# A change to a kernel

A Trainium2 kernel in raw Bass. Each change is traced through the code before it is run; then its result is given, and at the end why.

## The inputs

The reference program's inputs, by name, type and shape:

~~~text
x: float32 [8, 112, 256]
ctx_1024: float32 [8, 375, 256]
mask_Bx1xSxS2_bk1: bool [8, 1, 112, 375]
g_xattn: float32 [1]
g_ffn: float32 [1]
L0_xattn_Wq: float32 [256, 256]
L0_xattn_bq: float32 [256]
L0_xattn_Wk: float32 [256, 256]
L0_xattn_bk: float32 [256]
L0_xattn_Wv: float32 [256, 256]
L0_xattn_bv: float32 [256]
L0_xattn_Wo: float32 [256, 256]
L0_xattn_bo: float32 [256]
L0_ffn_W1: float32 [256, 64]
L0_ffn_b1: float32 [64]
L0_ffn_W2: float32 [64, 8]
L0_ffn_b2: float32 [8]
L0_ffn_Wa: float32 [8, 256, 1024]
L0_ffn_Wb: float32 [8, 1024, 256]
~~~

## The kernel

This version passes the check below. Parts that the changes do not touch are left out, as marked.

~~~python
from contextlib import ExitStack
import concourse.bass as bass
from concourse import mybir
F32 = mybir.dt.float32
F16 = mybir.dt.float16
BF16 = mybir.dt.bfloat16
U8 = mybir.dt.uint8
U32 = mybir.dt.uint32
ALU = mybir.AluOpType
ACT = mybir.ActivationFunctionType
AX = mybir.AxisListType
B, SQ, D, SK = 8, 112, 256, 375
NH, HD = 16, 16
DT = D // 128
KC = 3
CK = SK // KC
PAIRS = NH // 2
COUPLES = PAIRS // 2
HP = PAIRS // 2
# ... lines 20 to 25 left out
WSCALE = 64.0
CHUNK = 1024
PART = 512
PARTS = 8
# ... lines 30 to 36 stand in the diff
MISC_BANKS, TAIL_BANKS = (4, 6, 7), (6, 7)
def parts_at(b, slot):
# ... lines 39 to 46 left out
def there(b):
    return 0 <= b < B
# ... lines 49 to 62 stand in the diff
    "X2T": lambda i: ("pooled_done", i + 1), "BO": lambda i: ("bo_ready", 1), "MX0": lambda i: ("ms_done", 2 * i + 1),
    "MX1": lambda i: ("ms_done", 2 * i + 2), "CX0": lambda i: ("cx0_done", i + 1),
    "CX1": lambda i: ("cx1_done", i + 1), "Q": lambda i: ("qlo_done", i + 1), "OT": lambda i: ("on_done", i + 1),
    "K0": lambda i: ("klo_done", 2 * i + 1), "K1": lambda i: ("klo_done", 2 * i + 2), "ON": lambda i: ("ot_done", i + 1),
    "OP": lambda i: ("yo_done", i + 1), "H": lambda i: ("h_act", i + 1), "L": lambda i: ("lg_done", i + 1),
    "W": lambda i: ("wbc_done", i + 1),
}
class Spare:
# ... lines 71 to 84 left out
    def full(self, name):
        return self.at[name] + 1
# ... lines 87 to 96 left out
class Steps:
    def __init__(self, eng, sem):
        self.eng, self.sem, self.n = eng, sem, 0
    def link(self, ins):
        ins.then_inc(self.sem, 1)
        self.n += 1
        self.eng.wait_ge(self.sem, self.n)
def need(eng, sem, n):
    if n > 0:
        eng.wait_ge(sem, n)
def flamingo_layer(nc, x, ctx, mask, g_xattn, g_ffn, Wq, bq, Wk, bk, Wv, bv, Wo, bo,
                   W1, b1, W2, b2, Wa, Wb, out):
    with ExitStack() as stack:
        def sb(name, shape, dt=F32):
            return stack.enter_context(nc.sbuf_tensor(name, shape, dt))
        def sem(name):
            return stack.enter_context(nc.semaphore(name))
        k_scr = nc.dram_tensor("k_scr", [B, DT, HD, 2, PAIRS, SK], F16).ap()
        q_scr = nc.dram_tensor("q_scr", [B, DT, 2, HD, PAIRS, SQ], F16).ap()
        r_scr = nc.dram_tensor("r_scr", [B, SQ, D], F32).ap()
# ... lines 117 to 124 left out
        bo_r = sb("bo_r", [128, D])
# ... lines 126 to 129 left out
        gates = sb("gates", [128, 2])
        tgate = sb("tgate", [128, 2])
# ... lines 132 to 138 stand in the diff
        ctxT = sb("ctxT", [128, DT, SK])
        k_hl = sb("k_hl", [128, DT, 2, SK], F16)
        q_hl = sb("q_hl", [128, DT, 2, SQ], F16)
        kst = sb("kst", [128, 2, PAIRS * SK], F16)
        qbd = sb("qbd", [128, 2, 2, PAIRS, SQ], F16)
# ... lines 144 to 159 stand in the diff
        mv = sb("mv", [SQ, 2])
        ve = sb("ve", [SQ, 1])
# ... lines 162 to 164 left out
        stat2 = sb("stat2", [SQ, 6])
        mv2 = sb("mv2", [SQ, 2])
        ve2 = sb("ve2", [SQ, 1])
        nm2 = sb("nm2", [SQ, 1])
        rstd2 = sb("rstd2", [SQ, 1])
        nmr2 = sb("nmr2", [SQ, 1])
# ... lines 171 to 188 left out
        kst_flat = kst[:].rearrange("p a f -> p (a f)")
        h_f = kst_flat[0:SQ, 0:2 * FF].bitcast(F32)
        ob = [kst_flat[0:SQ, 2 * FF + 2 * D * i:2 * FF + 2 * D * (i + 1)].bitcast(F32) for i in range(2)]
        rb = [xa[:], kst_flat[0:SQ, 2 * FF + 4 * D:2 * FF + 6 * D].bitcast(F32)]
        hT = stage[:].rearrange("p a f -> p (a f)")[:, 0:FT * SQ].bitcast(F16)
# ... lines 194 to 200 stand in the diff
                 "v_done xt_done pooled_done cx0_done cx1_done qhi_done qlo_done khi_done klo_done on_done ot_done yo_done "
                 "mask_ready ln1_var ln1_rstd xn_done ln2_var ln2_rstd x2_done x2hi_done x2lo_done res_done pool_chain dve_step "
                 "h_act lg_done nmx_done e_done idx_done wdiag_done wbc_done idx_loaded "
                 "g1_done gelu_done ht_full hthi_done htlo_done g2_done y_done r_loaded0 r_loaded1 x2b_loaded0 x2b_loaded1 out_written0 out_written1").split()
# ... lines 205 to 210 stand in the diff
        part_loaded = [s["part_loaded%d" % i] for i in range(RING // 2)]
        def tile(b, g, c):
            return (b * COUPLES + g) * KC + c
# ... lines 214 to 217 left out
        def spare_bank(name):
            return bank[:, spare.bank(name), :]
# ... lines 220 to 224 left out
        def full(eng, name):
            eng.wait_ge(s["misc_full"], spare.full(name))
        block = stack.enter_context(nc.Block())
        @block.sync
        def _(sp):
            def load_x(b):
                if there(b):
                    need(sp, s["xt_done"], b)
                    sp.dma_start(xa[:, :], x[b, :, :]).then_inc(s["x_loaded"], 16)
            def load_ctx(b):
# ... lines 235 to 241 stand in the diff
                    sp.dma_start(mask_s[:, :], mask[b, :, :]).then_inc(s["mask_loaded"], 16)
            def write_q(b):
                if there(b):
                    for a in range(2):
                        sp.wait_ge(s["qlo_done" if a else "qhi_done"], b + 1 if a else 2 * b + 2)
                        for t in range(DT):
                            sp.dma_start(q_scr[b, t, a, :, :, :].rearrange("i j f -> j i f"),
                                         q_hl[:, t, a, :]).then_inc(s["q_written"], 16)
            def write_k(b, t):
                if there(b):
                    sp.wait_ge(s["klo_done"], b * 2 + t + 1)
                    sp.dma_start(k_scr[b, t, :, :, :, :].rearrange("i a j f -> j i a f"),
                                 k_hl[:, t, :, :]).then_inc(k_written[t], 16)
            def read_q(b, h):
                if there(b):
                    sp.wait_ge(s["q_written"], b * 64 + 64)
# ... lines 258 to 260 left out
                    for e in range(2):
                        sp.dma_start(qbd[64 * e:64 * e + 64, b % 2, e, HP * h:HP * h + HP, :].rearrange("p j f -> p (j f)"),
                                     bass.AP(q_scr.tensor, (b * DT + e) * (HD * 2 * run) + HP * h * SQ,
                                             [[run, 2 * HD], [0, 2], [1, HP * SQ]])).then_inc(kq_in[b % 2][h], 16)
            def read_k(b, h):
                if there(b):
                    need(sp, s["pe_st"], tile(b - 2, 2 * h + 2, 0))
# ... lines 268 to 284 stand in the diff
                    sp.dma_start(x2_scr[b, :, :], x2T[:].rearrange("p a f -> p (a f)")).then_inc(s["x2_written"], 16)
            def load_r(b):
                sp.wait_ge(s["r_written"], b * 16 + 16)
                sp.dma_start(rb[b % 2], r_scr[b, :, :]).then_inc(r_loaded[b % 2], 16)
            def load_x2(b):
                sp.wait_ge(s["x2_written"], b * 16 + 16)
                sp.dma_start(x2b[:, b % 2, :], x2_scr[b, :, :]).then_inc(x2b_loaded[b % 2], 16)
            def store_index(g):
                sp.wait_ge(s["idx_done"], g + 1)
                b0, n = ROUTES[g]
                sp.dma_start(idx_row[:, b0 * TOPK:(b0 + n) * TOPK], pidx[g][0:n, 0:TOPK]).then_inc(s["idx_loaded"], 16)
            def store_out(b):
                sp.wait_ge(s["y_done"], b + 1)
                sp.dma_start(out[b, :, :], ob[b % 2]).then_inc(out_written[b % 2], 16)
            load_x(0)
            load_ctx(0)
            sp.dma_start(wqkvo[:, 2, :, :], view_w(Wv)).then_inc(s["wv_loaded"], 16)
            for b in range(-2, B):
# ... lines 303 to 318 stand in the diff
                    load_x2(0)
# ... lines 320 to 328 stand in the diff
            store_out(0)
            load_r(2)
            load_x2(2)
            store_r(B - 1)
            store_x2(B - 1)
# ... lines 334 to 340 left out
            for i in range(2):
                sp.wait_ge(out_written[i], 16 * (B // 2))
        @block.gpsimd
        def _(pool):
# ... lines 345 to 358 left out
            def scale_part(k):
                st = stage[:, k % RING, :]
                pool.wait_ge(part_loaded[k % RING // 2], 16 * (k // RING) + 16)
                g.tensor_scalar(st, st, WSCALE, 1.0, ALU.mult, ALU.mult).then_inc(s["scaled"], 1)
            def lo_part(k):
                pool.wait_ge(s["hi_done"], k + 1)
                g.tensor_tensor(part_dst(k, 1), stage[:, k % RING, :], part_dst(k, 0), ALU.subtract).then_inc(s["lo_done"], 1)
            def norm(ve_, nm_, rstd_, nmr_, ready, n, signal):
                pool.wait_ge(ready, n)
                chain.link(g.tensor_tensor(rstd_[:, :], ve_[:, :], half[0:SQ, :], ALU.pow))
                g.tensor_tensor(nmr_[:, :], nm_[:, :], rstd_[:, :], ALU.mult).then_inc(signal, 1)
            def norm1(b):
                if there(b):
                    norm(ve, nm, rstd, nmr, s["ln1_var"], b + 1, s["ln1_rstd"])
            def norm2(b):
                if there(b):
                    norm(ve2, nm2, rstd2, nmr2, s["ln2_var"], b + 1, s["ln2_rstd"])
# ... lines 376 to 383 stand in the diff
                            base=0, pattern=[[-1, 128]], channel_multiplier=1).then_inc(s["ident_ready"], 1)
            norm1(0)
            for k in range(0, RING, 2):
                load_parts(k)
            pool.wait_ge(s["ident_ready"], 1)
            chain.link(g.tensor_copy(ident_b[:, :], ident[0:SQ, 0:SQ]))
            chain.link(g.memset(one[:, :], 1.0))
            chain.link(g.memset(ms[:].rearrange("p a f -> p (a f)"), 0.0))
# ... lines 392 to 398 stand in the diff
            g.dma_start(bo_r[:, :], bass.AP(bo.tensor, 0, [[0, 128], [1, D]])).then_inc(s["const_loaded"], 16)
            g.dma_start(w1_s[:, :, :], W1.rearrange("(t p) n -> p t n", p=128)).then_inc(s["const_loaded"], 16)
            g.dma_start(w2_s[:, :], W2).then_inc(s["const_loaded"], 16)
            g.dma_start(b1_c[:, :], b1.rearrange("(p o) -> p o", o=1), allow_slow_non_contiguous=True).then_inc(s["const_loaded"], 16)
            g.dma_start(b2_r[:, :], bass.AP(b2.tensor, 0, [[0, B], [1, NZ]])).then_inc(s["const_loaded"], 16)
            for b in range(-2, B):
                for slot in range(4):
# ... lines 406 to 420 stand in the diff
        def _(act):
            a = nc.scalar
# ... lines 423 to 427 left out
            a.dma_start(gates[:, 0:1], bass.AP(g_xattn.tensor, 0, [[0, 128], [1, 1]])).then_inc(s["g_loaded"], 16)
            a.dma_start(gates[:, 1:2], bass.AP(g_ffn.tensor, 0, [[0, 128], [1, 1]])).then_inc(s["g_loaded"], 16)
            a.dma_start(wqkvo[:, 3, :, :], view_w(Wo)).then_inc(s["wo_loaded"], 16)
            def exp_tile(b, g, c):
                if there(b):
# ... lines 433 to 435 left out
                    a.activation(pT[:, t % PRING, :], bank[0:CK, ST_BANKS[t % len(ST_BANKS)], 0:QUAD], ACT.Exp).then_inc(s["act_exp"], 1)
            def o_copy(b):
                if there(b):
                    act.wait_ge(s["pe_pv"], b * COUPLES + COUPLES)
                    if b > 0:
                        full(act, ("OT", b - 1))
                    a.activation(o_sb[:, :], bank[:, O_BANK, 0:QUAD], ACT.Copy).then_inc(s["act_o"], 1)
            def xt_copy(b):
                if there(b):
                    name = ("XT", b)
                    full(act, name)
                    a.activation(tT[:, :], spare_bank(name)[:, 0:DT * SQ], ACT.Copy).then_inc(s["xt_done"], 1)
            def ot_copy(b):
                if there(b):
                    name = ("ON", b)
                    full(act, name)
                    a.activation(tT[:, :], spare_bank(name)[:, 0:DT * SQ], ACT.Copy).then_inc(s["ot_done"], 1)
            def x2_hi(b):
                if there(b):
                    name = ("X2T", b)
                    full(act, name)
                    need(act, s["x2_written"], b * 16)
                    a.activation(x2T[:, 0, :], spare_bank(name)[:, 0:DT * SQ], ACT.Copy).then_inc(s["x2hi_done"], 1)
            def mask_bias(b):
                if there(b):
                    act.wait_ge(s["mask_loaded"], b * 16 + 16)
                    need(act, s["dve_max"], s1_no(b - 1, 0, 0))
                    need(act, s["pe_st"], tile(b - 1, 0, 0))
                    a.activation(maskb[:, b % 2, 0:SK], mask_s[:, :], ACT.Copy, scale=MASKED).then_inc(s["mask_ready"], 1)
            def normed(b):
                if there(b):
                    act.wait_ge(s["ln1_rstd"], b + 1)
                    a.activation(xa[:, :], xa[:, :], ACT.Identity, bias=nmr[:, :], scale=rstd[:, :]).then_inc(s["xn_done"], 1)
# ... lines 469 to 476 stand in the diff
                    full(act, name)
                    c, n = ((0, 2), (2, 1))[half_]
                    at = (b % 2) * (KC * NH * VC) + c * (NH * VC)
                    a.activation(bass.AP(vp, at, [[2 * KC * NH * VC, CK], [VC, n * NH], [1, HD]]),
                                 spare_bank(name)[0:CK, 0:n * D].rearrange("p (h i) -> p h i", i=HD), ACT.Copy).then_inc(s["v_done"], 1)
            def tanh_gates():
                act.wait_ge(s["g_loaded"], 32)
                a.activation(tgate[:, :], gates[:, :], ACT.Tanh).then_inc(s["gates_ready"], 1)
                act.wait_ge(s["gates_ready"], 1)
                act.wait_ge(s["wo_loaded"], 16)
                wo = wqkvo[:, 3, :, :].rearrange("p t n -> p (t n)")
                a.activation(wo, wo, ACT.Copy, scale=tgate[:, 0:1]).then_inc(s["wo_scaled"], 1)
            def max_copy(b, h):
                if there(b):
# ... lines 491 to 497 stand in the diff
                    full(act, name)
                    a.activation(ctxT[:, 0, :], spare_bank(name)[:, 0:SK], ACT.Copy).then_inc(s["cx0_done"], 1)
            def q_hi(b):
                if there(b):
                    name = ("Q", b)
                    full(act, name)
                    need(act, s["q_written"], b * 64)
                    for t in range(DT):
                        a.activation(q_hl[:, t, 0, :], spare_bank(name)[:, t * SQ:(t + 1) * SQ], ACT.Identity,
                                     bias=bq_c[:, t:t + 1]).then_inc(s["qhi_done"], 1)
            def k_hi(b, t):
                if there(b):
# ... lines 510 to 512 left out
                    a.activation(k_hl[:, t, 0, :], spare_bank(name)[:, 0:SK], ACT.Identity, bias=bk_c[:, t:t + 1]).then_inc(s["khi_done"], 1)
            def w_hi(k):
                if 0 <= k < NPART:
                    act.wait_ge(s["scaled"], k + 1)
                    a.activation(part_dst(k, 0), stage[:, k % RING, :], ACT.Copy).then_inc(s["hi_done"], 1)
            def route_hidden(g):
                n = ROUTES[g][1]
                act.wait_ge(s["const_loaded"], 80)
                full(act, ("H", g))
                a.activation(h_s[:, 0:n], spare_bank(("H", g))[0:RH, 0:n], ACT.Tanh, bias=b1_c[:, :], scale=1.0 / SQ).then_inc(s["h_act"], 1)
            def route_exp(g):
                n = ROUTES[g][1]
                act.wait_ge(s["nmx_done"], g + 1)
                a.activation(ez[0:n, :], lg[0:n, :], ACT.Exp, bias=nmx[0:n, :], accum_out=zs[0:n, :]).then_inc(s["e_done"], 1)
# ... lines 527 to 529 left out
            a.activation(wq, wq, ACT.Copy, scale=HD ** -0.5).then_inc(s["wq_scaled"], 1)
            for b in range(-2, B):
# ... lines 532 to 535 left out
                exp_tile(b, 0, 2)
                mask_bias(n)
# ... lines 538 to 548 stand in the diff
                if b == -2:
                    act.wait_ge(s["bq_loaded"], 16)
                    a.activation(bq_c[:, :], bq_c[:, :], ACT.Copy, scale=HD ** -0.5).then_inc(s["wq_scaled"], 1)
                    act.wait_ge(s["wq_scaled"], 2)
                    act.wait_ge(s["bk_loaded"], 16)
                q_hi(m)
                k_hi(m, 0)
                k_hi(m, 1)
# ... lines 557 to 581 stand in the diff
                a.activation(h_f[:, hf * 512:(hf + 1) * 512], bank[0:SQ, hf, :], ACT.Gelu_apprx_tanh,
                             scale=1.0 / WSCALE).then_inc(s["gelu_done"], 1)
            def ht_hi(u, hf):
                if hf == 0:
                    act.wait_ge(s["wbc_done"], 1 if u // TOPK < ROUTES[1][0] else 2)
                act.wait_ge(s["ht_full"], u * 2 + hf + 1)
                need(act, s["g2_done"], u)
# ... lines 589 to 594 stand in the diff
            for u in range(B * TOPK):
                for hf in range(2):
# ... lines 597 to 612 left out
        def _(dve):
            v = nc.vector
            st = Steps(dve, s["dve_step"])
            def row_max(b, p):
                if there(b):
                    if p == 0:
                        dve.wait_ge(s["mask_ready"], b + 1)
                    for e in range(2):
                        dve.wait_ge(s["pe_s1"], s1_no(b, p, e) + 1)
                        v.tensor_tensor_reduce(out=bank[0:SQ, e, 0:SK], in0=bank[0:SQ, e, 0:SK], in1=maskb[:, b % 2, 0:SK],
                                               scale=-1.0, scalar=3.0e38, op0=ALU.add, op1=ALU.min,
# ... lines 624 to 635 stand in the diff
                st.link(v.tensor_scalar(nm_[:, :], mv_[:, 0:1], -1.0, None, ALU.mult))
                v.tensor_scalar(ve_[:, :], mv_[:, 1:2], EPS, None, ALU.add).then_inc(ready, 1)
            def ln1_stats(b):
                if there(b):
                    dve.wait_ge(s["x_loaded"], b * 16 + 16)
                    layernorm_stats(xa[:, :], stat, mv, ve, nm, s["ln1_var"])
            def cx_copy(b):
                if there(b):
                    name = ("CX1", b)
                    full(dve, name)
                    v.tensor_copy(ctxT[:, 1, :], spare_bank(name)[:, 0:SK]).then_inc(s["cx1_done"], 1)
            def k_lo(b, t):
                if there(b):
                    dve.wait_ge(s["khi_done"], b * 2 + t + 1)
                    v.scalar_tensor_tensor(out=k_hl[:, t, 1, :], in0=spare_bank(("K%d" % t, b))[:, 0:SK], scalar=bk_c[:, t:t + 1],
                                           in1=k_hl[:, t, 0, :], op0=ALU.add, op1=ALU.subtract).then_inc(s["klo_done"], 1)
            def q_lo(b):
                if there(b):
                    name = ("Q", b)
                    dve.wait_ge(s["qhi_done"], 2 * b + 2)
                    for t in range(DT):
                        ins = v.scalar_tensor_tensor(out=q_hl[:, t, 1, :], in0=spare_bank(name)[:, t * SQ:(t + 1) * SQ], scalar=bq_c[:, t:t + 1],
                                                     in1=q_hl[:, t, 0, :], op0=ALU.add, op1=ALU.subtract)
                    ins.then_inc(s["qlo_done"], 1)
            def o_rows(b):
                if there(b):
                    name = ("OT", b)
                    full(dve, name)
                    src = spare_bank(name)[0:SQ, :].rearrange("q (p e i) -> q p e i", e=2, i=32)
                    st.link(v.reciprocal(rinv[:, :].rearrange("q (p e o) -> q p e o", e=2, o=1), src[:, :, :, HD:HD + 1]))
                    v.tensor_tensor(bass.AP(rows, 0, [[D, SQ], [HD, PAIRS], [D // 2, 2], [1, HD]]), src[:, :, :, 0:HD],
                                    bass.AP(rinv, 0, [[NH, SQ], [2, PAIRS], [1, 2], [0, HD]]), ALU.mult).then_inc(s["on_done"], 1)
            def residual(b):
                if there(b):
# ... lines 670 to 682 stand in the diff
                    dve.wait_ge(s["x2hi_done"], b + 1)
                    src = spare_bank(("X2T", b))[:, 0:DT * SQ]
                    v.tensor_tensor(x2T[:, 1, :], src, x2T[:, 0, :], ALU.subtract).then_inc(s["x2lo_done"], 1)
                    v.tensor_reduce(pooled[:, :, b:b + 1], src.rearrange("p (t f) -> p t f", t=DT), AX.X,
                                    ALU.add).then_inc(s["pooled_done"], 1)
            def route_logits(g):
                n = ROUTES[g][1]
                full(dve, ("L", g))
                v.tensor_tensor(lg[0:n, :], spare_bank(("L", g))[0:n, 0:NZ], b2_r[0:n, :], ALU.add).then_inc(s["lg_done"], 1)
                dve.wait_ge(s["lg_done"], g + 1)
                st.link(v.max(top[0:n, :], lg[0:n, :]))
                v.tensor_scalar(nmx[0:n, :], top[0:n, 0:1], -1.0, None, ALU.mult).then_inc(s["nmx_done"], 1)
            def route_top(g):
                n = ROUTES[g][1]
                dve.wait_ge(s["e_done"], g + 1)
                st.link(v.reciprocal(zr[0:n, :], zs[0:n, :]))
                st.link(v.tensor_scalar(pz[0:n, :], ez[0:n, :], zr[0:n, :], None, ALU.mult))
                st.link(v.max(ptop[0:n, :], pz[0:n, :]))
                v.max_index(pidx[g][0:n, :], ptop[0:n, :], pz[0:n, :]).then_inc(s["idx_done"], 1)
                st.link(v.tensor_reduce(ts[0:n, :], ptop[0:n, 0:TOPK], AX.X, ALU.add))
                st.link(v.reciprocal(tr[0:n, :], ts[0:n, :]))
                st.link(v.tensor_scalar(wz[0:n, :], ptop[0:n, 0:TOPK], tr[0:n, :], None, ALU.mult))
                v.tensor_tensor(wdiag[0:n, 0:n, :], bass.AP(wz, 0, [[TOPK, n], [0, n], [1, TOPK]]),
                                bass.AP(ident, 0, [[128, n], [1, n], [0, TOPK]]), ALU.mult).then_inc(s["wdiag_done"], 1)
            def route_shares(g):
                b0, n = ROUTES[g]
                full(dve, ("W", g))
                v.tensor_copy(wbc[:, b0 * TOPK:(b0 + n) * TOPK], spare_bank(("W", g))[:, 0:n * TOPK]).then_inc(s["wbc_done"], 1)
# ... lines 711 to 727 stand in the diff
                    dve.wait_ge(s["wq_scaled"], 2)
                q_lo(m)
                o_rows(o)
# ... lines 731 to 743 stand in the diff
                if b == -1:
                    dve.wait_ge(s["const_loaded"], 80)
                    dve.wait_ge(s["gates_ready"], 1)
                    full(dve, ("BO", 0))
                    v.scalar_tensor_tensor(out=bo_r[0:SQ, :], in0=bo_r[0:SQ, :], scalar=tgate[0:SQ, 0:1], in1=spare_bank(("BO", 0))[0:SQ, 0:D],
# ... lines 749 to 756 stand in the diff
                b, k = u // TOPK, u % TOPK
                if k == 0:
                    dve.wait_ge(s["wbc_done"], 1 if b < ROUTES[1][0] else 2)
                for hf in range(2):
                    dve.wait_ge(s["hthi_done"], u * 2 + hf + 1)
                    v.scalar_tensor_tensor(out=hT[:, FT * SQ + hf * 448:FT * SQ + hf * 448 + 448], in0=bank[:, 2 + hf, 0:448],
# ... lines 763 to 768 stand in the diff
                if u == 3:
                    residual(B - 1)
                if u == 4:
                    result(B - 1)
# ... lines 773 to 779 left out
                if k == TOPK - 1:
# ... lines 781 to 783 left out
                    v.scalar_tensor_tensor(out=ob[b % 2], in0=bank[0:SQ, 4 + b % 2, 0:D], scalar=tf_w[0:SQ, :], in1=rb[b % 2],
                                           op0=ALU.mult, op1=ALU.add).then_inc(s["y_done"], 1)
        @block.tensor
        def _(pe):
            T = nc.tensor
            wq_s, wk_s, wv_s, wo_s = (wqkvo[:, n, :, :] for n in range(4))
            def use(name):
# ... lines 791 to 793 left out
                return spare_bank(name)
            def use_full(ins):
                ins.then_inc(s["misc_full"], 1)
# ... lines 797 to 803 stand in the diff
                                 start=True, stop=True).then_inc(s["pe_s1"], 1)
            def st_tile(b, g, c):
                if there(b):
                    t = tile(b, g, c)
                    need(pe, s["act_exp"], t - len(ST_BANKS) + 1)
                    o = bank[:, ST_BANKS[t % len(ST_BANKS)], 0:QUAD]
                    w = 128 if c < KC - 1 else CK
                    T.matmul(o[0:w, :].rearrange("k (j q) -> k j q", j=4), maskb[:, b % 2, c * CK:c * CK + w],
                             bass.AP(ident_b, 0, [[SQ, SQ], [0, 4], [1, SQ]]), start=True, stop=False)
                    for i in range(2):
                        p = 2 * g + i
                        T.matmul(o[0:w, i * 2 * SQ:(i + 1) * 2 * SQ].rearrange("k (e q) -> k e q", e=2),
                                 kst[:, b % 2, p * SK + c * CK:p * SK + c * CK + w], qbd[:, b % 2, :, p, :],
                                 start=False, stop=False)
# ... lines 818 to 824 stand in the diff
                if there(b):
                    pe.wait_ge(s["act_exp"], tile(b, g, 2) + 1)
# ... lines 827 to 829 left out
                    for c in range(KC):
                        for j in range(4):
                            h = (j % 2) * PAIRS + 2 * g + j // 2
                            ins = T.matmul(bank[32 * j:32 * j + VC, O_BANK, g * SQ:(g + 1) * SQ], vp[:, b % 2, c, h, :],
                                           pT[:, tile(b, g, c) % PRING, j * SQ:(j + 1) * SQ], start=(c == 0), stop=(c == KC - 1))
                    ins.then_inc(s["pe_pv"], 1)
# ... lines 836 to 842 stand in the diff
            def k_proj(name, b, t):
                pe.wait_ge(s["wk_loaded"], 16)
# ... lines 845 to 864 left out
            def q_proj(name, b):
                pe.wait_ge(s["wq_scaled"], 1)
# ... lines 867 to 873 left out
            def bv_out(name, b):
                pe.wait_ge(s["bv_loaded"], 16)
                pe.wait_ge(s["wo_scaled"], 1)
                m = use(name)
                for t in range(DT):
                    ins = T.matmul(m[0:SQ, 0:D], bass.AP(bv_c, t, [[DT, 128], [0, SQ]]), wo_s[:, t, :], start=(t == 0), stop=(t == DT - 1))
                use_full(ins)
            def max_t(name, b, h):
# ... lines 882 to 888 stand in the diff
                for g in range(COUPLES):
                    ins = T.transpose(m[0:SQ, g * 128:(g + 1) * 128], o_sb[:, g * SQ:(g + 1) * SQ], ident[:, :])
                use_full(ins)
# ... lines 892 to 897 left out
            def o_proj(name, b):
                pe.wait_ge(s["wo_scaled"], 1)
                pe.wait_ge(s["ot_done"], b + 1)
                m = use(name)
                for t in range(DT):
                    ins = T.matmul(m[0:SQ, 0:D], tT[:, t * SQ:(t + 1) * SQ], wo_s[:, t, :], start=(t == 0), stop=(t == DT - 1))
                use_full(ins)
            def x2_t(name, b):
# ... lines 906 to 912 stand in the diff
                pe.wait_ge(s["const_loaded"], 80)
                pe.wait_ge(s["pooled_done"], b0 + n)
# ... lines 915 to 929 left out
            def put(name):
# ... lines 931 to 937 left out
                elif kind in ("MX0", "MX1"):
                    max_t(name, i, int(kind[2]))
                else:
# ... lines 941 to 947 stand in the diff
                    st_tile(b, slot, 0)
# ... lines 949 to 956 stand in the diff
            pe.wait_ge(s["idx_loaded"], 16)
# ... lines 958 to 1039 left out
~~~

## The check

Each version is built for the chip and then run in the instruction-level simulator with its race detector on. The run must end, and the outputs must be finite and agree with the reference within bounds. A version can fail by a data race, a semaphore race, a deadlock, NaN or inf, wrong values, a read of memory that it has not written, or a refusal by the build. The simulator fills memory that was never written with NaN and refuses most reads of bytes that still belong to an earlier tile. The race detector takes semaphore waits and drains, with what follows from them, as order. Queue order serves between TensorE's matmuls and transposes, except in the row-tile case below; on another engine it does not order a compute instruction's write after an earlier compute instruction's read, whatever the distance. It also counts as data races, when nothing orders them, two engines on one PSUM bank and 32-partition quadrant, reads included; two matmuls from different row tiles of one tiling mode into one bank and quadrant; and two Pool instructions in which different Q7 cores both read or both write the same 16 partitions, the cores being counted from each operand's start partition. A wait on an engine's compute instruction covers its earlier compute instructions. Most reads of SBUF or PSUM bytes last written under another tensor's name are refused, padding included.

## Change 1, to the kernel above

~~~diff
--- before.py
+++ after.py
@@ -30,7 +30,7 @@
 NPART = NZ * PARTS
 RING = 6
 PRING = 5
-ROUTES = ((0, B - 2), (B - 2, 2))
+ROUTES = ((0, B - 3), (B - 3, 3))
 VC = HD + 1
 ST_BANKS = (2, 3)
 O_BANK = 5
@@ -49,14 +49,13 @@
 def slot_uses(b, slot):
     n, m, o = b + 1, b + 2, b - 1
     every = (
-        (("V0", n), ("XT", m), ("V1", n), ("X2T", b - 2), ("MX1", b), ("CX0", m), ("CX1", m)),
-        (("Q", m), ("OT", o), ("K0", m), ("K1", m)),
+        (("V0", n), ("XT", m), ("V1", n), ("MX1", b), ("CX0", m), ("CX1", m)),
+        (("Q", m), ("OT", o), ("K0", m), ("K1", m), ("X2T", b - 2)),
         (("ON", o),),
         (("MX0", n), ("OP", o)),
     )
-    route = (None, ("H", 0), ("L", 0), ("W", 0))[slot]
-    more = [route] if b == B - 1 and route else [("BO", 0)] if (b, slot) == (-1, 3) else []
-    return [u for u in every[slot] if there(u[1])] + more
+    more = {(B - 2, 3): ("H", 0), (B - 1, 0): ("L", 0), (B - 1, 2): ("W", 0), (-1, 3): ("BO", 0)}.get((b, slot))
+    return [u for u in every[slot] if there(u[1])] + ([more] if more else [])
 TAIL = (("X2T", B - 2), ("OT", B - 1), ("ON", B - 1), ("OP", B - 1), ("X2T", B - 1), ("H", 1), ("L", 1), ("W", 1))
 FREED = {
     "V0": lambda i: ("v_done", 2 * i + 1), "V1": lambda i: ("v_done", 2 * i + 2), "XT": lambda i: ("xt_done", i + 1),
@@ -132,7 +131,7 @@
         tf_w = sb("tf_w", [128, 1])
         ident = sb("ident", [128, 128])
         ident_b = sb("ident_b", [SQ, SQ], BF16)
-        pick = sb("pick", [128, 8, 128], BF16)
+        pick = sb("pick", [128, 4, 128], BF16)
         half = sb("half", [128, 1])
         one = sb("one", [B, 1])
         ctx_s = sb("ctx_s", [CK, KC, D])
@@ -144,16 +143,17 @@
         vp = sb("vp", [CK, 2, KC, NH, VC])
         pT = sb("pT", [CK, PRING, QUAD])
         mask_s = sb("mask_s", [SQ, SK], U8)
-        maskb = sb("maskb", [SQ, 2, KC * 128], BF16)
-        ms = sb("ms", [128, 2, SQ], BF16)
+        maskb = sb("maskb", [SQ, 2, SK], BF16)
+        ms = sb("ms", [128, COUPLES, SQ], BF16)
         negmax = sb("negmax", [SQ, 2, NH])
         rest = sb("rest", [SQ, 8])
-        parts = sb("parts", [SQ, 2, 3, 8], BF16)
+        parts = sb("parts", [SQ, COUPLES, 3, 4], BF16)
         o_sb = sb("o_sb", [128, QUAD])
         rinv = sb("rinv", [SQ, NH])
         xa = sb("xa", [SQ, D])
         tT = sb("tT", [128, DT * SQ])
-        xr = sb("xr", [SQ, D])
+        xr = sb("xr", [SQ, 2, D])
+        x2 = sb("x2", [SQ, D])
         rows = sb("rows", [SQ, D])
         x2T = sb("x2T", [128, 2, DT * SQ], F16)
         stat = sb("stat", [SQ, 6])
@@ -194,7 +194,7 @@
         bank = stack.enter_context(nc.psum_tensor("bank", [128, 8, 512], F32))
         spare = Spare()
         names = ("wk_loaded wq_loaded wv_loaded wo_loaded bk_loaded bq_loaded bv_loaded const_loaded g_loaded "
-                 "ident_ready pick_ready zeroed gates_ready wq_scaled wo_scaled bo_ready tfw_done x_loaded ctx_loaded mask_loaded xr_loaded "
+                 "ident_ready pick_ready zeroed gates_ready wq_scaled wo_scaled bo_ready tfw_done x_loaded ctx_loaded mask_loaded xr_loaded0 xr_loaded1 "
                  "k_written0 k_written1 q_written kq_in00 kq_in01 kq_in10 kq_in11 r_written x2_written "
                  "part_loaded0 part_loaded1 part_loaded2 scaled hi_done lo_done "
                  "pe_s1 pe_st pe_pv misc_full dve_max act_exp act_o parts_done ms_done xr_ready "
@@ -205,6 +205,7 @@
         s = {n: sem(n) for n in names}
         k_written = [s["k_written0"], s["k_written1"]]
         kq_in = [[s["kq_in00"], s["kq_in01"]], [s["kq_in10"], s["kq_in11"]]]
+        xr_loaded = [s["xr_loaded0"], s["xr_loaded1"]]
         r_loaded = [s["r_loaded0"], s["r_loaded1"]]
         x2b_loaded = [s["x2b_loaded0"], s["x2b_loaded1"]]
         out_written = [s["out_written0"], s["out_written1"]]
@@ -235,7 +236,8 @@
                 if there(b):
                     need(sp, s["cx1_done"], b)
                     need(sp, s["cx0_done"], b)
-                    sp.dma_start(ctx_s[:, :, :], ctx[b, :, :].rearrange("(c r) d -> r c d", r=CK)).then_inc(s["ctx_loaded"], 16)
+                    for lo, hi in ((0, SQ), (SQ, CK)):
+                        sp.dma_start(ctx_s[lo:hi, :, :], ctx[b, :, :].rearrange("(c r) d -> r c d", r=CK)[lo:hi, :, :]).then_inc(s["ctx_loaded"], 16)
             def load_mask(b):
                 if there(b):
                     need(sp, s["mask_ready"], b)
@@ -268,17 +270,18 @@
                     need(sp, s["dve_max"], s1_no(b - 2, 4 * h + 4, 0))
                     for e in range(2):
                         sp.wait_ge(k_written[e], b * 16 + 16)
-                        sp.dma_start(kst[64 * e:64 * e + 64, b % 2, HP * h * SK:HP * (h + 1) * SK],
-                                     bass.AP(k_scr.tensor, (b * DT + e) * (HD * 2 * PAIRS * SK) + HP * h * SK,
-                                             [[0, 2], [PAIRS * SK, HD * 2], [1, HP * SK]])).then_inc(kq_in[b % 2][h], 16)
+                        for i in range(2):
+                            sp.dma_start(kst[64 * e + 32 * i:64 * e + 32 * i + 32, b % 2, HP * h * SK:HP * (h + 1) * SK],
+                                         bass.AP(k_scr.tensor, (b * DT + e) * (HD * 2 * PAIRS * SK) + HP * h * SK,
+                                                 [[PAIRS * SK, HD * 2], [1, HP * SK]])).then_inc(kq_in[b % 2][h], 16)
             def load_xr(b):
                 if there(b):
-                    need(sp, s["r_written"], b * 16)
-                    sp.dma_start(xr[:, :], x[b, :, :]).then_inc(s["xr_loaded"], 16)
+                    need(sp, s["r_written"], b * 16 - 16)
+                    sp.dma_start(xr[:, b % 2, :], x[b, :, :]).then_inc(xr_loaded[b % 2], 16)
             def store_r(b):
                 if there(b):
                     sp.wait_ge(s["res_done"], b + 1)
-                    sp.dma_start(r_scr[b, :, :], xr[:, :]).then_inc(s["r_written"], 16)
+                    sp.dma_start(r_scr[b, :, :], xr[:, b % 2, :]).then_inc(s["r_written"], 16)
             def store_x2(b):
                 if there(b):
                     sp.wait_ge(s["x2lo_done"], b + 1)
@@ -303,16 +306,17 @@
                 n, m, o = b + 1, b + 2, b - 1
                 read_q(n, 1)
                 read_k(n, 1)
+                load_xr(o)
+                load_mask(m)
                 load_x(m + 1)
-                load_mask(m)
+                load_ctx(m + 1)
+                write_q(m)
                 store_r(b - 2)
-                load_ctx(m + 1)
-                store_x2(b - 2)
-                write_q(m)
                 write_k(m, 0)
                 write_k(m, 1)
-                load_xr(o)
+                store_x2(b - 2)
                 if b == B - 1:
+                    store_index(0)
                     sp.wait_ge(s["xt_done"], B)
                     load_r(0)
                     sp.wait_ge(s["misc_full"], spare.full(("V1", B - 1)))
@@ -320,9 +324,8 @@
                     load_x2(1)
                 read_q(m, 0)
                 read_k(m, 0)
-            store_index(0)
+            load_xr(B - 1)
             store_r(B - 2)
-            load_xr(B - 1)
             sp.wait_ge(s["pe_st"], tile(B, 0, 0))
             load_r(1)
             store_x2(B - 2)
@@ -376,8 +379,8 @@
             def add_bo(b):
                 if there(b):
                     pool.wait_ge(s["bo_ready"], 1)
-                    pool.wait_ge(s["xr_loaded"], b * 16 + 16)
-                    g.tensor_tensor(xr[:, :], xr[:, :], bo_r[0:SQ, :], ALU.add).then_inc(s["xr_ready"], 1)
+                    pool.wait_ge(xr_loaded[b % 2], 16 * (b // 2) + 16)
+                    g.tensor_tensor(xr[:, b % 2, :], xr[:, b % 2, :], bo_r[0:SQ, :], ALU.add).then_inc(s["xr_ready"], 1)
             chain.link(g.memset(half[:, :], -0.5))
             chain.link(g.memset(ident[:, :], 0.0))
             g.affine_select(out=ident[:, :], in_=ident[:, :], compare_op=ALU.not_equal, fill=1.0,
@@ -392,7 +395,7 @@
             chain.link(g.memset(pick[:].rearrange("p a f -> p (a f)"), 0.0))
             for c in range(3):
                 ins = g.affine_select(out=pick[:, :, :], in_=pick[:, :, :], compare_op=ALU.not_equal, fill=1.0,
-                                      base=-8 * c, pattern=[[-1, 8], [0, 128]], channel_multiplier=1)
+                                      base=-4 * c, pattern=[[-1, 4], [0, 128]], channel_multiplier=1)
                 if c < 2:
                     chain.link(ins)
             ins.then_inc(s["pick_ready"], 1)
@@ -406,15 +409,17 @@
                     ks = parts_at(b, slot)
                     for k in parts_at(b + (slot + 1) // 4, (slot + 1) % 4):
                         scale_part(k)
+                    if slot == 0:
+                        norm2(b - 2)
                     if slot == 2:
-                        norm1(b + 3)
                         add_bo(b - 1)
                     if slot == 3:
-                        norm2(b - 1)
+                        norm1(b + 3)
                     for k in ks:
                         lo_part(k)
                         if k % 2:
                             load_parts(k + RING - 1)
+            norm2(B - 2)
             add_bo(B - 1)
             norm2(B - 1)
         @block.scalar
@@ -469,8 +474,10 @@
             def normed2(b):
                 if there(b):
                     act.wait_ge(s["ln2_rstd"], b + 1)
-                    full(act, ("ON", b))
-                    a.activation(rows[:, :], xr[:, :], ACT.Identity, bias=nmr2[:, :], scale=rstd2[:, :]).then_inc(s["x2_done"], 1)
+                    need(act, s["res_done"], b)
+                    if b > 0:
+                        full(act, ("X2T", b - 1))
+                    a.activation(x2[:, :], xr[:, b % 2, :], ACT.Identity, bias=nmr2[:, :], scale=rstd2[:, :]).then_inc(s["x2_done"], 1)
             def v_copy(b, half_):
                 if there(b):
                     name = ("V%d" % half_, b)
@@ -491,7 +498,8 @@
                     name = ("MX%d" % h, b)
                     full(act, name)
                     need(act, s["pe_st"], tile(b - 1, 2 * h + 2, 0))
-                    a.activation(ms[0:24, h, :], spare_bank(name).bitcast(BF16)[0:24, 0:SQ], ACT.Copy).then_inc(s["ms_done"], 1)
+                    a.activation(ms[0:12, 2 * h:2 * h + 2, :].rearrange("r c q -> r (c q)"),
+                                 spare_bank(name).bitcast(BF16)[0:12, 0:2 * SQ], ACT.Copy).then_inc(s["ms_done"], 1)
             def cx_copy(b):
                 if there(b):
                     name = ("CX0", b)
@@ -538,11 +546,11 @@
                 v_copy(n, 0)
                 xt_copy(m)
                 v_copy(n, 1)
-                x2_hi(b - 2)
                 max_copy(b, 1)
                 cx_copy(m)
                 for k in parts_at(b, 0):
                     w_hi(k)
+                normed2(b - 2)
                 exp_tile(b, 1, 0)
                 exp_tile(b, 1, 1)
                 exp_tile(b, 1, 2)
@@ -557,25 +565,25 @@
                 for k in parts_at(b, 1):
                     w_hi(k)
                 if b == B - 1:
-                    route_hidden(0)
+                    route_exp(0)
                 exp_tile(b, 2, 0)
                 exp_tile(b, 2, 1)
                 exp_tile(b, 2, 2)
+                x2_hi(b - 2)
                 ot_copy(o)
                 for k in parts_at(b, 2):
                     w_hi(k)
-                if b == B - 1:
-                    route_exp(0)
                 exp_tile(b, 3, 0)
                 exp_tile(b, 3, 1)
                 exp_tile(b, 3, 2)
                 max_copy(n, 0)
-                normed(m + 1)
                 for k in parts_at(b, 3):
                     w_hi(k)
+                normed(m + 1)
                 if b == -2:
                     tanh_gates()
-                normed2(o)
+                if b == B - 2:
+                    route_hidden(0)
             def gelu(u, hf):
                 act.wait_ge(s["g1_done"], u * 2 + hf + 1)
                 need(act, s["ht_full"], u * 2 - 1 + hf)
@@ -589,6 +597,7 @@
                 a.activation(hT[:, hf * 448:hf * 448 + 448], bank[:, 2 + hf, 0:448], ACT.Copy,
                              scale=wbc[:, u:u + 1]).then_inc(s["hthi_done"], 1)
             o_copy(B - 1)
+            normed2(B - 2)
             act.wait_ge(s["lo_done"], NPART)
             gelu(0, 0)
             gelu(0, 1)
@@ -624,12 +633,14 @@
                                                accum_out=negmax[:, b % 2, 2 * p + e:2 * p + e + 1]).then_inc(s["dve_max"], 1)
             def split_max(b, h):
                 if there(b):
-                    src = negmax[:, b % 2, 8 * h:8 * h + 8]
+                    src = negmax[:, b % 2, 8 * h:8 * h + 8].rearrange("q (c j) -> q c j", j=4)
+                    left = rest[:, :].rearrange("q (c j) -> q c j", j=4)
+                    one_, two, three = (parts[:, 2 * h:2 * h + 2, i, :] for i in range(3))
                     dve.wait_ge(s["dve_max"], s1_no(b, 4 * h + 4, 0))
-                    st.link(v.tensor_copy(parts[:, h, 0, :], src))
-                    st.link(v.tensor_tensor(rest[:, :], src, parts[:, h, 0, :], ALU.subtract))
-                    st.link(v.tensor_copy(parts[:, h, 1, :], rest[:, :]))
-                    v.tensor_tensor(parts[:, h, 2, :], rest[:, :], parts[:, h, 1, :], ALU.subtract).then_inc(s["parts_done"], 1)
+                    st.link(v.tensor_copy(one_, src))
+                    st.link(v.tensor_tensor(left, src, one_, ALU.subtract))
+                    st.link(v.tensor_copy(two, left))
+                    v.tensor_tensor(three, left, two, ALU.subtract).then_inc(s["parts_done"], 1)
             def layernorm_stats(src, stat_, mv_, ve_, nm_, ready):
                 st.link(v.bn_stats(stat_[:, :], src))
                 st.link(v.bn_aggr(mv_[:, :], stat_[:, :]))
@@ -670,13 +681,13 @@
                     name = ("OP", b)
                     full(dve, name)
                     dve.wait_ge(s["xr_ready"], b + 1)
-                    v.tensor_tensor(xr[:, :], spare_bank(name)[0:SQ, 0:D], xr[:, :], ALU.add).then_inc(s["yo_done"], 1)
+                    v.tensor_tensor(xr[:, b % 2, :], spare_bank(name)[0:SQ, 0:D], xr[:, b % 2, :], ALU.add).then_inc(s["yo_done"], 1)
                     dve.wait_ge(s["yo_done"], b + 1)
-                    layernorm_stats(xr[:, :], stat2, mv2, ve2, nm2, s["ln2_var"])
+                    layernorm_stats(xr[:, b % 2, :], stat2, mv2, ve2, nm2, s["ln2_var"])
             def result(b):
                 if there(b):
                     dve.wait_ge(s["x2_done"], b + 1)
-                    v.scalar_tensor_tensor(out=xr[:, :], in0=rows[:, :], scalar=tgate[0:SQ, 1:2], in1=xr[:, :], op0=ALU.mult,
+                    v.scalar_tensor_tensor(out=xr[:, b % 2, :], in0=x2[:, :], scalar=tgate[0:SQ, 1:2], in1=xr[:, b % 2, :], op0=ALU.mult,
                                            op1=ALU.add).then_inc(s["res_done"], 1)
             def x2_lo(b):
                 if there(b):
@@ -711,17 +722,16 @@
             v.memset(qbd[:].rearrange("p a e j f -> p (a e j f)"), 0.0).then_inc(s["zeroed"], 1)
             v.memset(vp[:].rearrange("p a c h i -> p (a c h i)"), 1.0).then_inc(s["zeroed"], 1)
             v.memset(bank[:, O_BANK, :], 0.0).then_inc(s["zeroed"], 1)
-            v.memset(maskb[:].rearrange("p a f -> p (a f)"), 0.0).then_inc(s["zeroed"], 1)
             ln1_stats(0)
-            dve.wait_ge(s["zeroed"], 4)
+            dve.wait_ge(s["zeroed"], 3)
             for b in range(-2, B):
                 n, m, o = b + 1, b + 2, b - 1
                 row_max(b, 6)
                 row_max(b, 7)
                 split_max(b, 1)
-                result(b - 2)
-                x2_lo(b - 2)
                 cx_copy(m)
+                if b == B - 1:
+                    route_logits(0)
                 row_max(n, 0)
                 row_max(n, 1)
                 if b == -2:
@@ -731,13 +741,15 @@
                 if b == -2:
                     dve.wait_ge(s["bk_loaded"], 16)
                 k_lo(m, 0)
+                result(b - 2)
                 k_lo(m, 1)
+                if b == B - 1:
+                    route_top(0)
                 row_max(n, 2)
                 row_max(n, 3)
                 split_max(n, 0)
+                x2_lo(b - 2)
                 ln1_stats(m + 1)
-                if b == B - 1:
-                    route_logits(0)
                 row_max(n, 4)
                 row_max(n, 5)
                 residual(o)
@@ -749,8 +761,6 @@
                                            op0=ALU.mult, op1=ALU.add).then_inc(s["bo_ready"], 1)
                     v.tensor_scalar(tf_w[:, :], tgate[:, 1:2], 1.0 / WSCALE, None, ALU.mult).then_inc(s["tfw_done"], 1)
                 if b == B - 1:
-                    route_top(0)
-                    result(o)
                     dve.wait_ge(s["tfw_done"], 1)
                     route_shares(0)
             for u in range(B * TOPK):
@@ -763,6 +773,7 @@
                                            scalar=wbc[:, u:u + 1], in1=hT[:, hf * 448:hf * 448 + 448],
                                            op0=ALU.mult, op1=ALU.subtract).then_inc(s["htlo_done"], 1)
                 if u == 0:
+                    result(B - 2)
                     x2_lo(B - 2)
                 if u == 1:
                     o_rows(B - 1)
@@ -797,7 +808,7 @@
             def s1(b, p):
                 if there(b):
                     if p % HP == 0:
-                        pe.wait_ge(kq_in[b % 2][p // HP], 64 * (b // 2 + 1))
+                        pe.wait_ge(kq_in[b % 2][p // HP], 96 * (b // 2 + 1))
                     for e in range(2):
                         need(pe, s["dve_max"], s1_no(b, p, e) - 1)
                         T.matmul(bank[0:SQ, e, 0:SK], qbd[:, b % 2, e, p, :], kst[:, b % 2, p * SK:(p + 1) * SK],
@@ -818,7 +829,7 @@
                     if c == 0:
                         pe.wait_ge(s["ms_done"], 2 * b + g // 2 + 1)
                     for j in range(4):
-                        ins = T.matmul(o[0:w, j * SQ:(j + 1) * SQ], pick[:, 4 * (g % 2) + j, 0:w], ms[:, g // 2, :],
+                        ins = T.matmul(o[0:w, j * SQ:(j + 1) * SQ], pick[:, j, 0:w], ms[:, g, :],
                                        start=False, stop=(j == 3))
                     ins.then_inc(s["pe_st"], 1)
             def pv(b, g):
@@ -836,7 +847,7 @@
             def ctx_t(name, b, t):
                 m = use(name)
                 if t == 0:
-                    pe.wait_ge(s["ctx_loaded"], b * 16 + 16)
+                    pe.wait_ge(s["ctx_loaded"], b * 32 + 32)
                 for c in range(KC):
                     ins = T.transpose(m[:, c * CK:(c + 1) * CK], ctx_s[:, c, t * 128:(t + 1) * 128], ident[0:CK, 0:CK])
                 use_full(ins)
@@ -882,7 +893,9 @@
                 pe.wait_ge(s["pick_ready"], 1)
                 pe.wait_ge(s["parts_done"], 2 * b + h + 1)
                 m = use(name).bitcast(BF16)
-                use_full(T.transpose(m[0:24, 0:SQ], parts[:, h, :, :].rearrange("q c h -> q (c h)"), ident_b[:, :]))
+                for i in range(2):
+                    ins = T.transpose(m[0:12, i * SQ:(i + 1) * SQ], parts[:, 2 * h + i, :, :].rearrange("q c j -> q (c j)"), ident_b[:, :])
+                use_full(ins)
             def o_t(name, b):
                 pe.wait_ge(s["act_o"], b + 1)
                 m = use(name)
@@ -906,7 +919,7 @@
                 pe.wait_ge(s["x2_done"], b + 1)
                 m = use(name)
                 for t in range(DT):
-                    ins = T.transpose(m[:, t * SQ:(t + 1) * SQ], rows[:, t * 128:(t + 1) * 128], ident[0:SQ, 0:SQ])
+                    ins = T.transpose(m[:, t * SQ:(t + 1) * SQ], x2[:, t * 128:(t + 1) * 128], ident[0:SQ, 0:SQ])
                 use_full(ins)
             def route_h(name, g):
                 b0, n = ROUTES[g]
@@ -941,7 +954,7 @@
                     {"XT": x_t, "X2T": x2_t, "BO": bv_out, "Q": q_proj, "OT": o_t, "ON": o_back,
                      "OP": o_proj, "H": route_h, "L": route_l, "W": route_w}[kind](name, i)
             pe.wait_ge(s["ident_ready"], 1)
-            pe.wait_ge(s["zeroed"], 4)
+            pe.wait_ge(s["zeroed"], 3)
             for b in range(-2, B):
                 for slot in range(4):
                     n, p = (b, 6) if slot == 0 else (b + 1, 2 * slot - 2)
@@ -949,8 +962,8 @@
                     s1(n, p)
                     st_tile(b, slot, 1)
                     pv(b if slot else b - 1, (slot - 1) % COUPLES)
+                    st_tile(b, slot, 2)
                     s1(n, p + 1)
-                    st_tile(b, slot, 2)
                     for name in slot_uses(b, slot):
                         put(name)
             pv(B - 1, COUPLES - 1)
~~~

### Trace

1. Hunks in order:
 - `ROUTES` becomes (0,5),(5,3). `slot_uses` moves X2T to slot 1, H0 to (6,3), L0 to (7,0) and W0 to (7,2), on banks 4, 6, 7.
 - `pick` has 4 blocks; `maskb` has 375 columns and loses its memset, so `zeroed` counts 3; `ms` and `parts` go per couple.
 - `xr` gets two slots, `x2` is new, `xr_loaded` splits by parity.
 - ctx load is two DMAs (32 per batch); each kst load is two (`kq_in` 96).
 - `load_xr` waits one store less. The SP order changes in loop and tail.
 - Pool moves norm1 and norm2; ACT and DVE move normed2, x2_hi, x2_lo, result and the route steps.
 - `s1(n, p + 1)` swaps with `st_tile(b, slot, 2)`; max transposes are split in two.

2. Route group 0. H0 at (6,3) waits `pooled_done` 5. `x2_lo(b - 2)` at b=6 is x2_lo(4), the fifth. L0 at (7,0) follows `route_hidden(0)` at the end of ACT's iteration 6. `route_logits(0)`, `route_exp(0)`, `route_top(0)` then precede W at (7,2) with no backward dependency. Group 1 waits `pooled_done` 8.

3. Spare banks. Is any bank taken before its release can come? Under three-bank rotation the middle order is V0, XT, V1, MX1, CX0, CX1, Q, OT, K0, K1, X2T, ON, MX0, OP. X2T follows OT (`on_done`, o_rows before it is needed), ON follows K0, MX0 follows K1, OP follows X2T (`pooled_done`, slot 2). V1 follows OP of the previous iteration. The class body of `Spare` is left out; under rotation no cycle appears.

4. Max path. `base=-4 * c` with pattern [-1,4] fills where partition = 4c+j, rows 0..11. `parts[:, 2 * h + i, :, :]` flattens to 3*4 = 12 columns in the same order. `negmax` index 2p+e with p = 2g+i gives 4g+j, so couple g holds its own four. The second transpose starts 224 bytes in, 4-byte aligned with even length, which the Trainium skill's PSUM page needs for 2-byte transposes to land at their own addresses. Rows 12..127 of `ms` stay at the memset zero, and max_copy waits `tile(b - 1, 2 * h + 2, 0)`, past both couples' old reads.

5. `maskb`. Widest reads: c=1 covers 125..253, c=2 covers 250..375. `mask_bias` writes 0:375, so no byte is unwritten without the memset.

6. kst and ctx. Per (parity, half): 2 q DMAs and 4 k DMAs, 96; the old constant 64 was 2+2, so the left-out lines before them add none. Partitions 64e+32i match the former [[0,2],[row,32]] source. ctx pieces 0:112 and 112:125 cover all 125 rows, and the wait is b*32+32.

7. `x2`. Writer is `normed2(b)`, after `res_done` b (old DVE read over) and full X2T b-1 (old PE read over). Readers x2_t and result wait `x2_done` b+1. `rows` is rewritten by o_rows(b) after full(OT,b), which covers the earlier ON(b-1) on PE.

8. LN scratch. `residual(b-1)` rewrites ve2 and nm2 late in iteration b. `result(b-2)`, earlier on DVE, waited `x2_done`, which follows ln2_rstd and Pool's reads. Closed.

9. Engine order. Could st_tile(b,slot,2) before s1(n,p+1) lock? It needs tile t-2 exponentiated, that is exp(b,slot,0), whose ACT predecessors need only earlier PE work: normed(m+1) needs ln1_stats in DVE's slot 2, normed2(b-2) needs residual from iteration b-1. SP meets store_r(b-2) (result, slot 1), then the k writes, then store_x2 (slot 2), then reads for the next iteration. `store_index(0)` needs route_top(0) only. No cycle.

10. `xr` slots in the loop. `need(sp, s["r_written"], b * 16 - 16)`: load_xr(2) at iteration 3 waits 16, and only store_r(0) has been issued, at iteration 2. At iteration 5 load_xr(4) waits 48 with stores 0..2 issued. At iteration 7 load_xr(6) waits 80 with stores 0..4 issued. Each wait needs the full total issued, so one store at a time is open and the slot's old store has landed.

11. `xr` in the tail. Iteration 7 issues store_r(5); then `load_xr(B - 1)` waits 7*16-16 = 96, stores 0..5 in full. Next `store_r(B - 2)` issues store 6, toward 112. After it come the pe_st wait, load_r(1) (waits 32), store_x2(6), store_out(0), load_r(2) (waits 48), load_x2(2), then `store_r(B - 1)`, whose only wait is `res_done` 8. Does anything make store 6 complete before store 7 is issued? Formerly load_xr(7) waited 112 and did so. Now load_xr(7) precedes store 6 and uses slot 1, store 6 reads slot 0, and result(7) writes slot 1. The chain to `res_done` 8 (xr_loaded[1], xr_ready, residual, norm2, normed2(7), result(7)) never passes through `r_written` 112.

12. Who waits on the value in between? `load_r(b)` waits `b * 16 + 16`: load_r(6) needs 112 before reading r_scr[6]. Calls for batches 3..7 must lie in left-out lines 334-340, right after store_x2(7), since every batch needs `rb` and batches 0..2 are loaded before. There `r_written` is at 96 with two 16-count DMAs open, so 112 can be met by store 7's increments or a mix. The Trainium skill's DMA page says that completion is not FIFO per issuing engine and that two DMAs in flight on one semaphore can pass such a wait before the first has landed. Sharing the SP queue is therefore no order between these two stores' increments.

13. Does another wait cover store 6? store_x2(7) follows x2_hi(7), which waits `x2_written` 112. No printed call waits for `r_written` 112.

14. Space: `xr` and `x2` add 2048 bytes, `ms` 448; `pick` saves 1024 and `maskb` 36, net 1436. The total cannot be formed.

15. Weighing. Loop counts, banks and layouts close. What stays open is the `r_written` wait of 112 in the tail, met by either of two unordered stores. In time store 6 probably lands first, so values would look right, but the detector judges by order; the same fault would also leave r_scr[6] unordered with its load. The forecast is a semaphore race on `r_written`, with a data-race label as the lesser alternative.

Verdict before the run: it fails with a semaphore race (chance of passing: 14 in 100).

### Result

The version passed the check. It also gave the right result on a Trainium2 chip.

## Why change 1 passed

A near version failed with a semaphore race:

~~~text
SemaphoreRace: SP (I-216) increments semaphore 120:xr_loaded from 16 to 32 and is not ordered after Pool (I-643)'s wait for it >= 16, which can be met by SP (I-171) (incremented it to 16) and also by this update: on hardware the wait may pass after either.
~~~

From that version to this one:

~~~diff
--- before.py
+++ after.py
@@ -195,5 +195,5 @@
         spare = Spare()
         names = ("wk_loaded wq_loaded wv_loaded wo_loaded bk_loaded bq_loaded bv_loaded const_loaded g_loaded "
-                 "ident_ready pick_ready zeroed gates_ready wq_scaled wo_scaled bo_ready tfw_done x_loaded ctx_loaded mask_loaded xr_loaded "
+                 "ident_ready pick_ready zeroed gates_ready wq_scaled wo_scaled bo_ready tfw_done x_loaded ctx_loaded mask_loaded xr_loaded0 xr_loaded1 "
                  "k_written0 k_written1 q_written kq_in00 kq_in01 kq_in10 kq_in11 r_written x2_written "
                  "part_loaded0 part_loaded1 part_loaded2 scaled hi_done lo_done "
@@ -206,4 +206,5 @@
         k_written = [s["k_written0"], s["k_written1"]]
         kq_in = [[s["kq_in00"], s["kq_in01"]], [s["kq_in10"], s["kq_in11"]]]
+        xr_loaded = [s["xr_loaded0"], s["xr_loaded1"]]
         r_loaded = [s["r_loaded0"], s["r_loaded1"]]
         x2b_loaded = [s["x2b_loaded0"], s["x2b_loaded1"]]
@@ -277,5 +278,5 @@
                 if there(b):
                     need(sp, s["r_written"], b * 16 - 16)
-                    sp.dma_start(xr[:, b % 2, :], x[b, :, :]).then_inc(s["xr_loaded"], 16)
+                    sp.dma_start(xr[:, b % 2, :], x[b, :, :]).then_inc(xr_loaded[b % 2], 16)
             def store_r(b):
                 if there(b):
@@ -379,5 +380,5 @@
                 if there(b):
                     pool.wait_ge(s["bo_ready"], 1)
-                    pool.wait_ge(s["xr_loaded"], b * 16 + 16)
+                    pool.wait_ge(xr_loaded[b % 2], 16 * (b // 2) + 16)
                     g.tensor_tensor(xr[:, b % 2, :], xr[:, b % 2, :], bo_r[0:SQ, :], ALU.add).then_inc(s["xr_ready"], 1)
             chain.link(g.memset(half[:, :], -0.5))
~~~

The riskiest place is the two-slot `xr`. `need(sp, s["r_written"], b * 16 - 16)` demands nothing for batches 0 and 1, so both loads can be open before Pool's first add.

The near version counted both on one `xr_loaded`. Its message says that the second SP load (I-216, 16 to 32) is not ordered after Pool's wait for 16 (I-643), which I-171 was meant to meet. I-171 and I-216 are likely `load_xr(0)` and `load_xr(1)`.

Here `.then_inc(xr_loaded[b % 2], 16)` and `pool.wait_ge(xr_loaded[b % 2], 16 * (b // 2) + 16)` give each slot its own count. The next load on semaphore 0, `load_xr(2)`, waits for `r_written` 16. Store 0 needs `res_done` 1, which follows the add that waited. In general `load_xr(b)` waits for stores 0 to b-2, so the previous wait on its parity is past, and the slot's old data has been read.

The rule is in the message, and the Trainium skill's DMA page agrees: one semaphore per in-flight slot. The chip run gave the right result for this version; the near version on a chip is not run.

The trace in hindsight. Step 12 went wrong. It said of `r_written` that "112 can be met by store 7's increments or a mix", and step 15 made that the forecast. Step 11 is right that no printed wait between `store_r(B - 2)` and `store_r(B - 1)` covers the first store's completion. But no printed call waits for 112 either: the printed tail calls are `load_xr(B - 1)`, `load_r(1)` and `load_r(2)`, which wait for 96, 32 and 48, all covered by stores 0 to 5. Step 12 assumed a bare wait for 112 with nothing stronger before it. The calls of the later loads are not printed, and the pass only shows that the checker found no race there.

Step 1 listed the `xr_loaded` split, yet no step ran its counts. Step 10 had the fact that closes it, since `load_xr(2)` waits for 16 on `r_written`, but applied it only to the slot's bytes. The byte sum of 1436 in step 14 recounts correctly.

To carry over. When a buffer fed by DMA goes from one slot to two and its load waits one store less, check that each slot has its own load semaphore if two loads can be open at once, and that the slot's next load is ordered after the consumer's previous wait or after the increments which that wait counted. A suspected count race needs the waiter in the printed lines before it decides a forecast.
